# A change to a kernel

A Trainium2 kernel in Tile for eight cores. Each change is traced through the code before it is run; then its result is given, and at the end why.

## The inputs

From the reference program:

~~~python
kernel_name = 'mk_adj_resnorm_d2_adj_r2_54deed'
~~~

The reference program's inputs, by name, type and shape, before any split over the cores:

~~~text
x: bfloat16 [4096, 256]
adj: bfloat16 [4096, 4096]
L0_gnn_W: bfloat16 [256, 256]
L0_gnn_b: bfloat16 [256]
L1_gnn_W_sa: bfloat16 [256, 256]
L1_gnn_a_sa: bfloat16 [1, 512]
L1_gnn_W_gcnb: bfloat16 [256, 256]
L1_gnn_b_gcnb: bfloat16 [256]
L1_gnn_Wa: bfloat16 [1, 512]
L1_gnn_ba: bfloat16 [1]
L1_gnn_Wb: bfloat16 [1, 512]
L1_gnn_bb: bfloat16 [1]
~~~

## The kernel

This version passes the check below. Lines that stand in the diff are not repeated here, as marked.

~~~python
# ... lines 1 to 14 stand in the diff
    x, adj = ins["x"], ins["adj"]
    with ExitStack() as st:
# ... lines 17 to 31 stand in the diff
            return t
        def load_b(name, row, n):
# ... lines 34 to 56 stand in the diff
        nc.gpsimd.affine_select(out=ident[:], in_=ones[:], compare_op=A.is_equal, fill=0.0, base=0,
                                pattern=[[-1, 128]], channel_multiplier=1)
        onesF = sb.tile([128, 128], F32, name="onesF")
# ... lines 60 to 109 stand in the diff
                    j = wk.tile([128, 256], F32, name="junk")
                    nc.vector.scalar_tensor_tensor(out=j[:], in0=Wsa[:, c, :], scalar=1.0,
                                                   in1=aB[:, s * 256:(s + 1) * 256], op0=A.mult, op1=A.mult,
                                                   accum_out=vcol[:, c, s:s + 1])
                    dv = wk.tile([128, 128], F32, name="dv")
                    nc.vector.tensor_scalar(out=dv[:], in0=identF[:], scalar1=vcol[:, c, s:s + 1],
# ... lines 116 to 286 stand in the diff
~~~

## The check

Each version is built for the chip and then run in the instruction-level simulator with its race detector on. The run must end, and the outputs must be finite and agree with the reference within bounds. A version can fail by a data race, a semaphore race, a deadlock, NaN or inf, wrong values, a read of memory that it has not written, or a refusal by the build. The simulator fills memory that was never written with NaN and refuses most reads of bytes that still belong to an earlier tile. Tile gives a tile its slot at its first write; tiles of one tag take their slots in the order in which the code first writes them, while other ready work may be reordered; a deadlock over slots is found when the kernel is built.

## Change 1, to the kernel above

~~~diff
--- before.py
+++ after.py
@@ -1,14 +1,15 @@
 from contextlib import ExitStack
+import concourse.bass as bass
 import concourse.tile as tile
 from concourse import mybir
 F32 = mybir.dt.float32
 BF = mybir.dt.bfloat16
 A = mybir.AluOpType
 AF = mybir.ActivationFunctionType
+ET = mybir.EngineType
 GROUPS = [list(range(8))]
 def input_shard_spec():
-    rows = ("core_a", "core_b", "hbm")
-    return {"x": (rows, None), "adj": (rows, None)}
+    return {"adj": (("core_a", "core_b", "hbm"), None)}
 def kernel(tc, ins, outs):
     nc = tc.nc
     out = outs[0]
@@ -17,15 +18,17 @@
         sb = st.enter_context(tc.sbuf_pool(name="sb", bufs=1))
         wk = st.enter_context(tc.sbuf_pool(name="wk", bufs=2))
         ps = st.enter_context(tc.psum_pool(name="ps", bufs=2))
-        xg = sb.tile([128, 8, 4, 256], BF, name="xg")
         x1g = [sb.tile([128, 8, 2, 130], F32, name=f"x1g{h}") for h in range(2)]
         og = [sb.tile([128, 8, 256], BF, name=f"og{b}") for b in range(4)]
         nat = [sb.tile([128, 4096], BF, name=f"nat{b}") for b in range(4)]
+        xa = [sb.tile([128, 8, 256], BF, name=f"xa{b}") for b in range(4)]
         xo = sb.tile([128, 4, 256], BF, name="xo")
-        nc.sync.dma_start(out=nat[0][:], in_=adj[0:128, :])
-        nc.sync.dma_start(out=xo[:], in_=x.rearrange("(b p) f -> p b f", p=128))
-        for b in range(1, 4):
-            nc.sync.dma_start(out=nat[b][:], in_=adj[b * 128:(b + 1) * 128, :])
+        xv = x.rearrange("(r b p) f -> b p r f", r=8, b=4, p=128)
+        def load_adj(b, pieces):
+            w = 4096 // pieces
+            for k in range(pieces):
+                nc.sync.dma_start(out=nat[b][:, k * w:(k + 1) * w],
+                                  in_=adj[b * 128:(b + 1) * 128, k * w:(k + 1) * w])
         def load_w(name, ap):
             t = sb.tile([128, 2, 256], BF, name=name)
             nc.sync.dma_start(out=t[:], in_=ap.rearrange("(c p) f -> p c f", p=128))
@@ -34,23 +37,34 @@
             t = sb.tile([128, n], BF, name=name)
             nc.sync.dma_start(out=t[:], in_=row[:].partition_broadcast(128))
             return t
-        W0 = load_w("W0", ins["L0_gnn_W"])
-        b0 = load_b("b0", ins["L0_gnn_b"], 256)
-        Wsa = load_w("Wsa", ins["L1_gnn_W_sa"])
-        aB = load_b("aB", ins["L1_gnn_a_sa"][0, :], 512)
-        waB = load_b("waB", ins["L1_gnn_Wa"][0, :], 512)
-        wbB = load_b("wbB", ins["L1_gnn_Wb"][0, :], 512)
-        baB = load_b("baB", ins["L1_gnn_ba"], 1)
-        bbB = load_b("bbB", ins["L1_gnn_bb"], 1)
-        Wg = load_w("Wg", ins["L1_gnn_W_gcnb"])
-        wsaL = load_b("wsaL", ins["L1_gnn_W_sa"][255, :], 256)
-        wgL = load_b("wgL", ins["L1_gnn_W_gcnb"][255, :], 256)
-        bg = sb.tile([1, 256], BF, name="bg")
-        nc.sync.dma_start(out=bg[:], in_=ins["L1_gnn_b_gcnb"].rearrange("(o f) -> o f", o=1))
-        wcol = sb.tile([128, 2, 2], BF, name="wcol")
-        for k, nm in enumerate(("L1_gnn_Wa", "L1_gnn_Wb")):
-            nc.sync.dma_start(out=wcol[:, k, :], in_=ins[nm][0, 0:256].rearrange("(c p) -> p c", p=128),
-                              )
+        with tc.manual_schedule(engines={ET.SP}):
+            load_adj(0, 4)
+            load_adj(1, 2)
+            for b in range(4):
+                nc.sync.dma_start(out=xa[b][:], in_=xv[b])
+            load_adj(2, 2)
+            pid = nc.sync.partition_id()
+            nc.sync.dma_start(out=xo[:], in_=x[bass.ds(pid * 512, 512), :].rearrange("(b p) f -> p b f", p=128))
+            W0 = load_w("W0", ins["L0_gnn_W"])
+            b0 = load_b("b0", ins["L0_gnn_b"], 256)
+            Wsa = load_w("Wsa", ins["L1_gnn_W_sa"])
+            aB = load_b("aB", ins["L1_gnn_a_sa"][0, :], 512)
+            load_adj(3, 2)
+            Wg = load_w("Wg", ins["L1_gnn_W_gcnb"])
+            wgL = load_b("wgL", ins["L1_gnn_W_gcnb"][255, :], 256)
+            wsaL = load_b("wsaL", ins["L1_gnn_W_sa"][255, :], 256)
+            waB = load_b("waB", ins["L1_gnn_Wa"][0, :], 512)
+            wbB = load_b("wbB", ins["L1_gnn_Wb"][0, :], 512)
+            bab = sb.tile([128, 2], BF, name="bab")
+            nc.sync.dma_start(out=bab[:, 0:1], in_=ins["L1_gnn_ba"][:].partition_broadcast(128))
+            nc.sync.dma_start(out=bab[:, 1:2], in_=ins["L1_gnn_bb"][:].partition_broadcast(128))
+            bg = sb.tile([1, 256], BF, name="bg")
+            nc.sync.dma_start(out=bg[:], in_=ins["L1_gnn_b_gcnb"].rearrange("(o f) -> o f", o=1))
+            wcol = sb.tile([128, 2, 2], BF, name="wcol")
+            for k, nm in enumerate(("L1_gnn_Wa", "L1_gnn_Wb")):
+                nc.sync.dma_start(out=wcol[:, k, :], in_=ins[nm][0, 0:256].rearrange("(c p) -> p c", p=128))
+        zw = sb.tile([128, 512], BF, name="zw")
+        nc.vector.memset(zw[:], 0.0)
         ones = sb.tile([128, 128], BF, name="ones")
         nc.gpsimd.memset(ones[:], 1.0)
         ident = sb.tile([128, 128], BF, name="ident")
@@ -60,50 +74,70 @@
         nc.gpsimd.memset(onesF[:], 1.0)
         identF = sb.tile([128, 128], F32, name="identF")
         nc.gpsimd.tensor_copy(out=identF[:], in_=ident[:])
-        mhalf = sb.tile([128, 4], F32, name="mhalf")
+        mhalf = sb.tile([128, 1], F32, name="mhalf")
         nc.gpsimd.memset(mhalf[:], -0.5)
-        with tc.collective(replica_groups=GROUPS, sems=10,
-                           shared_outs=[t[:] for t in (xg, *x1g, *og)]) as cc:
-            def gather(k, dst, src):
-                pat = "R p f -> S p R f" if len(src.shape) == 2 else "R p b f -> S p R b f"
-                inc = cc.remote_dma_broadcast_einops(dst, src, remote_sem=cc.sems[k], repeat=pat)
-                cc.wait_inc(cc.sems[k], inc, acquire=[dst])
-            gather(0, xg[:], xo[:])
-            adjT = sb.tile([128, 32, 512], BF, name="adjT")
-            mask = sb.tile([128, 32, 512], BF, name="mask")
-            deg = sb.tile([128, 4], F32, name="deg")
-            dinv = sb.tile([128, 4], F32, name="dinv")
-            degp = sb.tile([128, 4], F32, name="degp")
-            Dd = sb.tile([128, 4, 128], BF, name="Dd")
-            Ds = sb.tile([128, 4, 128], BF, name="Ds")
-            ev = [0]
-            def transposes(b):
-                for g in range(4):
-                    tp = ps.tile([128, 8, 128], BF, name="tp", tag="tp", bufs=2)
-                    for k in range(8):
-                        nc.tensor.transpose(tp[:, k, :], nat[b][:, (g * 8 + k) * 128:(g * 8 + k + 1) * 128], ident[:])
-                    dst = adjT[:, g * 8:(g + 1) * 8, b * 128:(b + 1) * 128]
-                    if ev[0] % 3 == 2:
-                        nc.vector.tensor_copy(out=dst, in_=tp[:])
-                    else:
-                        nc.scalar.copy(out=dst, in_=tp[:])
-                    ev[0] += 1
-            for b in range(4):
-                with tc.high_priority():
-                    nc.vector.tensor_scalar(out=mask[:, b * 8:(b + 1) * 8, :].rearrange("p k i -> p (k i)"), in0=nat[b][:], scalar1=0.0, scalar2=0.0,
-                                            op0=A.not_equal, op1=A.add, accum_out=deg[:, b:b + 1])
-                    nc.vector.tensor_scalar(out=deg[:, b:b + 1], in0=deg[:, b:b + 1], scalar1=1.0,
-                                            scalar2=None, op0=A.max)
-                    nc.vector.reciprocal(out=dinv[:, b:b + 1], in_=deg[:, b:b + 1])
-                nc.vector.tensor_scalar(out=degp[:, b:b + 1], in0=deg[:, b:b + 1], scalar1=1.0,
-                                        scalar2=None, op0=A.add)
-                nc.vector.tensor_scalar(out=Dd[:, b, :], in0=ident[:], scalar1=degp[:, b:b + 1],
-                                        scalar2=None, op0=A.mult)
-                nc.vector.tensor_scalar(out=Ds[:, b, :], in0=ident[:], scalar1=deg[:, b:b + 1],
-                                        scalar2=None, op0=A.mult)
-                transposes(b)
-            vcol = sb.tile([128, 2, 2], F32, name="vcol")
-            vB = [sb.tile([128, 256], F32, name=f"vB{s}") for s in range(2)]
+        pl = [sb.tile([128, 2, 130], F32, name=f"pl{h}") for h in range(2)]
+        for h in range(2):
+            nc.gpsimd.memset(pl[h][:].bitcast(BF)[:, :, 255:256], 1.0)
+        Wsap = sb.tile([128, 2, 257], BF, name="Wsap")
+        nc.gpsimd.memset(Wsap[:, 0, 256:257], 0.0)
+        nc.gpsimd.tensor_copy(out=Wsap[:, 1, 256:257], in_=ident[:, 127:128])
+        adjT = sb.tile([128, 32, 512], BF, name="adjT")
+        mask = sb.tile([128, 32, 512], BF, name="mask")
+        deg = sb.tile([128, 4], F32, name="deg")
+        rdeg = sb.tile([128, 4], F32, name="rdeg")
+        degp = sb.tile([128, 4], F32, name="degp")
+        Dd = sb.tile([128, 4, 128], BF, name="Dd")
+        Ds = sb.tile([128, 4, 128], BF, name="Ds")
+        vcol = sb.tile([128, 2, 2], F32, name="vcol")
+        vB = [sb.tile([128, 256], F32, name=f"vB{s}") for s in range(2)]
+        Wgp = sb.tile([128, 2, 258], BF, name="Wgp")
+        x1 = sb.tile([128, 4, 256], BF, name="x1")
+        sl = sb.tile([128, 4], F32, name="sl")
+        pp = sb.tile([128, 4], F32, name="pp")
+        cab = sb.tile([128, 4, 2], F32, name="cab")
+        U = sb.tile([128, 4, 256], F32, name="U")
+        ev = [0]
+        def transposes(b):
+            for g in range(4):
+                tp = ps.tile([128, 8, 128], BF, name="tp", tag="tp", bufs=2)
+                for k in range(8):
+                    nc.tensor.transpose(tp[:, k, :], nat[b][:, (g * 8 + k) * 128:(g * 8 + k + 1) * 128], ident[:])
+                dst = adjT[:, g * 8:(g + 1) * 8, b * 128:(b + 1) * 128]
+                if ev[0] % 3 == 2:
+                    nc.vector.tensor_copy(out=dst, in_=tp[:])
+                else:
+                    nc.scalar.copy(out=dst, in_=tp[:])
+                ev[0] += 1
+        def degrees(b):
+            nc.vector.tensor_scalar(out=mask[:, b * 8:(b + 1) * 8, :].rearrange("p k i -> p (k i)"),
+                                    in0=nat[b][:], scalar1=0.0, scalar2=0.0,
+                                    op0=A.not_equal, op1=A.add, accum_out=deg[:, b:b + 1])
+            nc.vector.tensor_scalar(out=deg[:, b:b + 1], in0=deg[:, b:b + 1], scalar1=1.0,
+                                    scalar2=None, op0=A.max)
+            nc.vector.reciprocal(out=rdeg[:, b:b + 1], in_=deg[:, b:b + 1])
+            nc.vector.tensor_scalar(out=degp[:, b:b + 1], in0=deg[:, b:b + 1], scalar1=1.0,
+                                    scalar2=None, op0=A.add)
+            nc.vector.tensor_scalar(out=Dd[:, b, :], in0=ident[:], scalar1=degp[:, b:b + 1],
+                                    scalar2=None, op0=A.mult)
+            nc.vector.tensor_scalar(out=Ds[:, b, :], in0=ident[:], scalar1=deg[:, b:b + 1],
+                                    scalar2=None, op0=A.mult)
+        def layer0_agg(h):
+            agg = ps.tile([128, 2, 256], F32, name="agg", tag="agg", bufs=2)
+            for jb in range(4):
+                for r in range(8):
+                    for fb in range(2):
+                        nc.tensor.matmul(agg[:, fb, :], lhsT=xa[jb][:, r, fb * 128:(fb + 1) * 128],
+                                         rhs=adjT[:, r * 4 + jb, h * 256:(h + 1) * 256],
+                                         start=(jb == 0 and r == 0 and fb == 0), stop=False,
+                                         skip_group_check=True)
+            for fb in range(2):
+                for q in range(2):
+                    b = 2 * h + q
+                    nc.tensor.matmul(agg[:, fb, q * 128:(q + 1) * 128], lhsT=xo[:, b, fb * 128:(fb + 1) * 128],
+                                     rhs=Dd[:, b, :], start=False, stop=True, skip_group_check=True)
+            return agg
+        def v_vectors():
             for s in range(2):
                 pv = ps.tile([128, 256], F32, name="pv", tag="pj", bufs=3)
                 for c in range(2):
@@ -116,171 +150,214 @@
                                             scalar2=None, op0=A.mult)
                     nc.tensor.matmul(pv[:, c * 128:(c + 1) * 128], lhsT=onesF[:], rhs=dv[:], start=True, stop=True)
                 nc.vector.tensor_copy(out=vB[s][:], in_=pv[:])
-            Wsap = sb.tile([128, 2, 257], BF, name="Wsap")
-            Wgp = sb.tile([128, 2, 258], BF, name="Wgp")
-            nc.gpsimd.memset(Wsap[:, 0, 256:257], 0.0)
-            nc.gpsimd.tensor_copy(out=Wsap[:, 1, 256:257], in_=ident[:, 127:128])
+                m6 = wk.tile([128, 6], F32, name="v6")
+                m2 = wk.tile([128, 2], F32, name="v2")
+                nc.vector.bn_stats(out=m6[:], in_=vB[s][:])
+                nc.vector.bn_aggr(out=m2[:], in_=m6[:])
+                nc.vector.tensor_scalar(out=vB[s][:], in0=vB[s][:], scalar1=m2[:, 0:1], scalar2=None,
+                                        op0=A.subtract)
+        def derived_weights():
             for c in range(2):
                 nc.vector.tensor_tensor(out=Wsap[:, c, 0:256], in0=Wsa[:, c, :], in1=wsaL[:], op=A.subtract)
                 nc.vector.tensor_tensor(out=Wgp[:, c, 0:256], in0=Wg[:, c, :], in1=wgL[:], op=A.subtract)
                 for k, wB in enumerate((waB, wbB)):
                     nc.vector.tensor_tensor(out=Wgp[:, c, 256 + k:257 + k], in0=wcol[:, k, c:c + 1],
                                             in1=wB[:, 255:256], op=A.subtract)
-            x1 = sb.tile([128, 4, 256], BF, name="x1")
-            pl = [sb.tile([128, 2, 130], F32, name=f"pl{h}") for h in range(2)]
-            for h in range(2):
-                nc.gpsimd.memset(pl[h][:].bitcast(BF)[:, :, 255:256], 1.0)
-            sl = sb.tile([128, 4], F32, name="sl")
-            pp = sb.tile([128, 4], F32, name="pp")
-            cab = sb.tile([128, 4, 2], F32, name="cab")
+        def stats(u):
+            s6 = wk.tile([128, 6], F32, name="s6")
+            mv = wk.tile([128, 2], F32, name="mv", bufs=4)
+            rs = wk.tile([128, 1], F32, name="rs", bufs=4)
+            nc.vector.bn_stats(out=s6[:], in_=u)
+            nc.vector.bn_aggr(out=mv[:], in_=s6[:])
+            nc.vector.tensor_scalar(out=rs[:], in0=mv[:, 1:2], scalar1=1e-5, scalar2=None, op0=A.add)
+            nc.gpsimd.tensor_tensor(out=rs[:], in0=rs[:], in1=mhalf[:], op=A.pow)
+            return mv, rs
+        def dot(dst, a, wB):
+            j = wk.tile([128, 256], F32, name="junk")
+            nc.vector.scalar_tensor_tensor(out=j[:], in0=a, scalar=1.0, in1=wB,
+                                           op0=A.mult, op1=A.mult, accum_out=dst)
+        def norm(dst, u, mv, rs):
+            nc.vector.tensor_scalar(out=dst, in0=u, scalar1=mv[:, 0:1], scalar2=rs[:],
+                                    op0=A.subtract, op1=A.mult)
+        def layer0_rows(h, agg):
+            aT = wk.tile([128, 2, 256], BF, name="aT")
+            sts = []
+            for q in range(2):
+                b = 2 * h + q
+                cs = slice(q * 128, (q + 1) * 128)
+                (nc.scalar.copy if q == 0 else nc.vector.tensor_copy)(out=aT[:, :, cs], in_=agg[:, :, cs])
+                P = ps.tile([128, 256], F32, name="P", tag="pj", bufs=3)
+                nc.tensor.matmul(P[:], lhsT=Ds[:, b, :], rhs=b0[:], start=True, stop=False)
+                for c in range(2):
+                    nc.tensor.matmul(P[:], lhsT=aT[:, c, cs], rhs=W0[:, c, :], start=False, stop=(c == 1))
+                y = wk.tile([128, 256], F32, name="y")
+                nc.scalar.activation(out=y[:], in_=P[:], func=AF.Relu, scale=rdeg[:, b:b + 1])
+                nc.vector.tensor_tensor(out=U[:, b, :], in0=y[:], in1=xo[:, b, :], op=A.add)
+                sts.append(stats(U[:, b, :]))
+            for q in range(2):
+                b = 2 * h + q
+                mv, rs = sts[q]
+                sd = wk.tile([128, 1], F32, name="sd")
+                dot(sd[:], U[:, b, :], vB[1][:])
+                norm(pl[h][:, q, :].bitcast(BF)[:, 0:255], U[:, b, 0:255], mv, rs)
+                nc.vector.tensor_scalar(out=pl[h][:, q, 129:130], in0=sd[:], scalar1=rs[:], scalar2=-0.99,
+                                        op0=A.mult, op1=A.mult)
+                nc.scalar.activation(out=pl[h][:, q, 128:129], in_=pl[h][:, q, 129:130], func=AF.Exp,
+                                     scale=0.01 / 0.99)
+            return sts
+        def layer0_after(h, sts):
+            for q in range(2):
+                b = 2 * h + q
+                mv, rs = sts[q]
+                dot(sl[:, b:b + 1], U[:, b, :], vB[0][:])
+                nc.vector.tensor_scalar(out=sl[:, b:b + 1], in0=sl[:, b:b + 1], scalar1=rs[:], scalar2=None,
+                                        op0=A.mult)
+                dl = wk.tile([128, 128], F32, name="dv")
+                nc.vector.tensor_scalar(out=dl[:], in0=identF[:], scalar1=sl[:, b:b + 1], scalar2=None, op0=A.mult)
+                nc.tensor.matmul(slb[:, b * 128:(b + 1) * 128], lhsT=onesF[:], rhs=dl[:], start=True, stop=True)
+                nc.scalar.activation(out=pp[:, b:b + 1], in_=sl[:, b:b + 1], func=AF.Exp, scale=-0.01)
+        def own_terms(h, sts):
+            for q in range(2):
+                b = 2 * h + q
+                norm(x1[:, b, :], U[:, b, :], *sts[q])
+                dot(cab[:, b, 0:1], x1[:, b, :], waB[:, 256:512])
+                dot(cab[:, b, 1:2], x1[:, b, :], wbB[:, 256:512])
+                nc.vector.tensor_tensor(out=cab[:, b, :], in0=cab[:, b, :], in1=bab[:], op=A.add)
+        def edge_weights(h, ih):
+            ics = slice(ih * 256, (ih + 1) * 256)
+            for r in range(8):
+                for q in range(2):
+                    blk = r * 4 + 2 * h + q
+                    fl = x1g[h][:, r, q, 128:130]
+                    E = wk.tile([128, 256], BF, name="E", bufs=4)
+                    nc.scalar.activation(out=E[:], in_=slb[:, ics], func=AF.Exp, scale=-0.99, bias=fl[:, 1:2])
+                    nc.vector.tensor_tensor(out=mask[:, blk, ics], in0=E[:], in1=mask[:, blk, ics], op=A.min)
+                    if ih == 0:
+                        nc.vector.tensor_scalar(out=xa[2 * h + q][:, r, :],
+                                                in0=x1g[h][:, r, q, :].bitcast(BF)[:, 0:256], scalar1=fl[:, 0:1],
+                                                scalar2=None, op0=A.mult)
+        def agg_b(h):
+            for r in range(8):
+                for q in range(2):
+                    blk = r * 4 + 2 * h + q
+                    for c in range(2):
+                        nc.tensor.matmul(TB[c][:], lhsT=x1g[h][:, r, q, :].bitcast(BF)[:, c * 128:(c + 1) * 128],
+                                         rhs=adjT[:, blk, :], start=(h == 0 and r == 0 and q == 0),
+                                         stop=(h == 1 and r == 7 and q == 1))
+        def agg_a(t, h, lo, n):
+            for r in range(8):
+                for q in range(2):
+                    blk = r * 4 + 2 * h + q
+                    for c in range(2):
+                        nc.tensor.matmul(t[:, c, :], lhsT=xa[2 * h + q][:, r, c * 128:(c + 1) * 128],
+                                         rhs=mask[:, blk, lo * 128:(lo + n) * 128],
+                                         start=(h == 0 and r == 0 and q == 0 and c == 0),
+                                         stop=(h == 1 and r == 7 and q == 1), skip_group_check=True)
+        bT = sb.tile([128, 2, 512], BF, name="bT")
+        att = sb.tile([128, 4, 2], F32, name="att")
+        zb = sb.tile([128, 4, 256], F32, name="zb")
+        def rows_b(b):
+            cs = slice(b * 128, (b + 1) * 128)
+            P = ps.tile([128, 258], F32, name="Pb", tag="pj", bufs=3)
+            for c in range(2):
+                nc.tensor.matmul(P[:], lhsT=bT[:, c, cs], rhs=Wgp[:, c, :], start=(c == 0), stop=False,
+                                 skip_group_check=True)
+            nc.tensor.matmul(P[:, 0:256], lhsT=ones[0:1, :], rhs=bg[:], start=False, stop=True,
+                             skip_group_check=True)
+            nc.vector.tensor_tensor(out=att[:, b, :], in0=P[:, 256:258], in1=cab[:, b, :], op=A.add)
+            nc.scalar.activation(out=att[:, b, :], in_=att[:, b, :], func=AF.Tanh, scale=0.5)
+            nc.vector.tensor_scalar(out=att[:, b, :], in0=att[:, b, :], scalar1=0.5, scalar2=0.5,
+                                    op0=A.mult, op1=A.add)
+            nc.vector.tensor_scalar(out=zb[:, b, :], in0=P[:, 0:256], scalar1=att[:, b, 1:2], scalar2=None,
+                                    op0=A.mult)
+            nc.vector.tensor_tensor(out=att[:, b, 0:1], in0=att[:, b, 0:1], in1=pp[:, b:b + 1], op=A.mult)
+        aT1 = sb.tile([128, 2, 512], BF, name="aT1")
+        x2 = sb.tile([128, 4, 256], BF, name="x2")
+        outv = out.rearrange("(r b p) f -> b p r f", r=8, b=4, p=128)
+        def finish_rows(b, t, ts):
+            cs = slice(b * 128, (b + 1) * 128)
+            nc.scalar.copy(out=aT1[:, 0, cs], in_=t[:, 0, ts])
+            nc.vector.tensor_copy(out=aT1[:, 1, cs], in_=t[:, 1, ts])
+            P = ps.tile([128, 257], F32, name="Pa", tag="pj", bufs=3)
+            for c in range(2):
+                nc.tensor.matmul(P[:], lhsT=aT1[:, c, cs], rhs=Wsap[:, c, :], start=(c == 0), stop=(c == 1))
+            den = wk.tile([128, 1], F32, name="den")
+            nc.vector.tensor_scalar(out=den[:], in0=P[:, 256:257], scalar1=pp[:, b:b + 1], scalar2=1e-5,
+                                    op0=A.mult, op1=A.add)
+            nc.vector.reciprocal(out=den[:], in_=den[:])
+            nc.vector.tensor_tensor(out=den[:], in0=den[:], in1=att[:, b, 0:1], op=A.mult)
+            z = wk.tile([128, 256], F32, name="z")
+            nc.vector.scalar_tensor_tensor(out=z[:], in0=P[:, 0:256], scalar=den[:], in1=zb[:, b, :],
+                                           op0=A.mult, op1=A.add)
+            t1 = wk.tile([128, 256], F32, name="t1")
+            nc.scalar.activation(out=t1[:], in_=z[:], func=AF.Tanh, scale=0.5)
+            u = wk.tile([128, 256], F32, name="u")
+            nc.vector.scalar_tensor_tensor(out=u[:], in0=t1[:], scalar=0.5, in1=x1[:, b, :],
+                                           op0=A.mult, op1=A.add)
+            mv, rs = stats(u[:])
+            norm(x2[:, b, :], u[:], mv, rs)
+        with tc.collective(replica_groups=GROUPS, sems=6,
+                           shared_outs=[t[:] for t in (*x1g, *og)]) as cc, \
+                tc.manual_schedule(engines={ET.PE, ET.Pool}):
+            def gather(k, dst, src):
+                pat = "R p f -> S p R f" if len(src.shape) == 2 else "R p b f -> S p R b f"
+                inc = cc.remote_dma_broadcast_einops(dst, src, remote_sem=cc.sems[k], repeat=pat)
+                cc.wait_inc(cc.sems[k], inc, acquire=[dst])
+            def send_rows(b):
+                gather(2 + b, og[b][:], x2[:, b, :])
+                nc.sync.dma_start(out=outv[b], in_=og[b][:])
+            pw = ps.tile([128, 512], F32, name="pw", tag="slb", bufs=1)
+            for k in range(8):
+                nc.tensor.matmul(pw[:], lhsT=zw[:, 0:128], rhs=zw[:], start=True, stop=True)
             slb = ps.tile([128, 512], F32, name="slb", tag="slb", bufs=1)
-            def layernorm(u, dsts):
-                s6 = wk.tile([128, 6], F32, name="s6")
-                mv = wk.tile([128, 2], F32, name="mv")
-                rs = wk.tile([128, 1], F32, name="rs")
-                nc.vector.bn_stats(out=s6[:], in_=u[:])
-                nc.vector.bn_aggr(out=mv[:], in_=s6[:])
-                nc.vector.tensor_scalar(out=rs[:], in0=mv[:, 1:2], scalar1=1e-5, scalar2=None, op0=A.add)
-                nc.gpsimd.tensor_tensor(out=rs[:], in0=rs[:], in1=mhalf[:, 0:1], op=A.pow)
-                for dst, n in dsts:
-                    nc.vector.tensor_scalar(out=dst, in0=u[:, 0:n], scalar1=mv[:, 0:1], scalar2=rs[:],
-                                            op0=A.subtract, op1=A.mult)
-            for h in range(2):
-                agg = ps.tile([128, 2, 256], F32, name="agg", tag="agg", bufs=2)
-                for fb in range(2):
-                    for q in range(2):
-                        b = 2 * h + q
-                        nc.tensor.matmul(agg[:, fb, q * 128:(q + 1) * 128], lhsT=xo[:, b, fb * 128:(fb + 1) * 128],
-                                         rhs=Dd[:, b, :], start=(fb == 0 and q == 0), stop=False, skip_group_check=True)
-                for jb in range(4):
-                    for r in range(8):
-                        for fb in range(2):
-                            nc.tensor.matmul(agg[:, fb, :], lhsT=xg[:, r, jb, fb * 128:(fb + 1) * 128],
-                                             rhs=adjT[:, r * 4 + jb, h * 256:(h + 1) * 256],
-                                             start=False, stop=(jb == 3 and r == 7), skip_group_check=True)
-                aT = wk.tile([128, 2, 256], BF, name="aT")
-                for q in range(2):
-                    b = 2 * h + q
-                    cs = slice(q * 128, (q + 1) * 128)
-                    nc.scalar.copy(out=aT[:, :, cs], in_=agg[:, :, cs])
-                    P = ps.tile([128, 256], F32, name="P", tag="pj", bufs=3)
-                    nc.tensor.matmul(P[:], lhsT=Ds[:, b, :], rhs=b0[:], start=True, stop=False)
-                    for c in range(2):
-                        nc.tensor.matmul(P[:], lhsT=aT[:, c, cs], rhs=W0[:, c, :], start=False, stop=(c == 1))
-                    y = wk.tile([128, 256], F32, name="y")
-                    nc.scalar.activation(out=y[:], in_=P[:], func=AF.Relu, scale=dinv[:, b:b + 1])
-                    u = wk.tile([128, 256], F32, name="u")
-                    nc.vector.tensor_tensor(out=u[:], in0=y[:], in1=xo[:, b, :], op=A.add)
-                    layernorm(u, [(x1[:, b, :], 256), (pl[h][:, q, :].bitcast(BF)[:, 0:255], 255)])
-                    def dot(dst, wB):
-                        j = wk.tile([128, 256], F32, name="junk")
-                        nc.vector.scalar_tensor_tensor(out=j[:], in0=x1[:, b, :], scalar=1.0, in1=wB,
-                                                       op0=A.mult, op1=A.mult, accum_out=dst)
-                    sr = wk.tile([128, 1], F32, name="sr")
-                    dot(sr[:], vB[1][:])
-                    plf = pl[h][:, q, 128:130]
-                    nc.scalar.activation(out=plf[:, 0:1], in_=sr[:], func=AF.Exp, scale=-0.01)
-                    nc.vector.tensor_scalar(out=plf[:, 1:2], in0=sr[:], scalar1=-0.99, scalar2=None, op0=A.mult)
-                gather(4 + h, x1g[h][:], pl[h][:])
-                for q in range(2):
-                    b = 2 * h + q
-                    def dot(dst, wB):
-                        j = wk.tile([128, 256], F32, name="junk")
-                        nc.vector.scalar_tensor_tensor(out=j[:], in0=x1[:, b, :], scalar=1.0, in1=wB,
-                                                       op0=A.mult, op1=A.mult, accum_out=dst)
-                    dot(sl[:, b:b + 1], vB[0][:])
-                    dot(cab[:, b, 0:1], waB[:, 256:512])
-                    dot(cab[:, b, 1:2], wbB[:, 256:512])
-                    nc.vector.tensor_tensor(out=cab[:, b, 0:1], in0=cab[:, b, 0:1], in1=baB[:], op=A.add)
-                    nc.vector.tensor_tensor(out=cab[:, b, 1:2], in0=cab[:, b, 1:2], in1=bbB[:], op=A.add)
-                    nc.scalar.activation(out=pp[:, b:b + 1], in_=sl[:, b:b + 1], func=AF.Exp, scale=-0.01)
-                    dl = wk.tile([128, 128], F32, name="dv")
-                    nc.vector.tensor_scalar(out=dl[:], in0=identF[:], scalar1=sl[:, b:b + 1], scalar2=None, op0=A.mult)
-                    nc.tensor.matmul(slb[:, b * 128:(b + 1) * 128], lhsT=onesF[:], rhs=dl[:], start=True, stop=True)
+            transposes(0)
+            transposes(1)
+            degrees(0)
+            degrees(1)
+            agg0 = layer0_agg(0)
+            transposes(2)
+            s0 = layer0_rows(0, agg0)
+            v_vectors()
+            gather(0, x1g[0][:], pl[0][:])
+            transposes(3)
+            degrees(2)
+            degrees(3)
+            agg1 = layer0_agg(1)
+            layer0_after(0, s0)
+            TB = [ps.tile([128, 512], F32, name=f"TB{c}", tag="tp", bufs=2) for c in range(2)]
             for g in range(4):
                 nc.vector.tensor_scalar(out=mask[:, g * 8:(g + 1) * 8, :], in0=adjT[:, g * 8:(g + 1) * 8, :],
                                         scalar1=0.0, scalar2=None, op0=A.not_equal)
-            for h in range(2):
-                for r in range(8):
-                    for q in range(2):
-                        blk = r * 4 + 2 * h + q
-                        src = x1g[h][:, r, q, :].bitcast(BF)
-                        fl = x1g[h][:, r, q, 128:130]
-                        E = wk.tile([128, 512], BF, name="E", bufs=4)
-                        nc.scalar.activation(out=E[:], in_=slb[:], func=AF.Exp, scale=-0.99, bias=fl[:, 1:2])
-                        nc.vector.tensor_tensor(out=mask[:, blk, :], in0=E[:], in1=mask[:, blk, :], op=A.min)
-                        nc.vector.tensor_scalar(out=xg[:, r, 2 * h + q, :], in0=src[:, 0:256], scalar1=fl[:, 0:1],
-                                                scalar2=None, op0=A.mult)
-            TB = [ps.tile([128, 512], F32, name=f"TB{c}", tag="tp", bufs=2) for c in range(2)]
-            for h in range(2):
-                for r in range(8):
-                    for q in range(2):
-                        blk = r * 4 + 2 * h + q
-                        for c in range(2):
-                            nc.tensor.matmul(TB[c][:], lhsT=x1g[h][:, r, q, :].bitcast(BF)[:, c * 128:(c + 1) * 128],
-                                             rhs=adjT[:, blk, :], start=(h == 0 and r == 0 and q == 0),
-                                             stop=(h == 1 and r == 7 and q == 1))
-            bT = sb.tile([128, 2, 512], BF, name="bT")
+            s1 = layer0_rows(1, agg1)
+            gather(1, x1g[1][:], pl[1][:])
+            edge_weights(0, 0)
+            agg_b(0)
+            layer0_after(1, s1)
+            ta0 = ps.tile([128, 2, 256], F32, name="ta0", tag="agg", bufs=2)
+            agg_a(ta0, 0, 0, 2)
+            edge_weights(0, 1)
+            derived_weights()
+            own_terms(0, s0)
+            own_terms(1, s1)
+            agg_b(1)
+            edge_weights(1, 0)
             for c in range(2):
                 nc.scalar.copy(out=bT[:, c, :], in_=TB[c][:])
-            att = sb.tile([128, 4, 2], F32, name="att")
-            zb = sb.tile([128, 4, 256], F32, name="zb")
+            agg_a(ta0, 1, 0, 2)
+            edge_weights(1, 1)
             for b in range(4):
-                cs = slice(b * 128, (b + 1) * 128)
-                P = ps.tile([128, 258], F32, name="Pb", tag="pj", bufs=3)
-                for c in range(2):
-                    nc.tensor.matmul(P[:], lhsT=bT[:, c, cs], rhs=Wgp[:, c, :], start=(c == 0), stop=False,
-                                     skip_group_check=True)
-                nc.tensor.matmul(P[:, 0:256], lhsT=ones[0:1, :], rhs=bg[:], start=False, stop=True,
-                                 skip_group_check=True)
-                nc.vector.tensor_tensor(out=att[:, b, :], in0=P[:, 256:258], in1=cab[:, b, :], op=A.add)
-                nc.scalar.activation(out=att[:, b, :], in_=att[:, b, :], func=AF.Tanh, scale=0.5)
-                nc.vector.tensor_scalar(out=att[:, b, :], in0=att[:, b, :], scalar1=0.5, scalar2=0.5,
-                                        op0=A.mult, op1=A.add)
-                nc.vector.tensor_scalar(out=zb[:, b, :], in0=P[:, 0:256], scalar1=att[:, b, 1:2], scalar2=None,
-                                        op0=A.mult)
-                nc.vector.tensor_tensor(out=att[:, b, 0:1], in0=att[:, b, 0:1], in1=pp[:, b:b + 1], op=A.mult)
-            TA = [ps.tile([128, 512], F32, name=f"TA{c}", tag="agg", bufs=2) for c in range(2)]
-            for r in range(8):
-                for q in range(2):
-                    blk = r * 4 + q
-                    for c in range(2):
-                        nc.tensor.matmul(TA[c][:], lhsT=xg[:, r, q, c * 128:(c + 1) * 128], rhs=mask[:, blk, :],
-                                         start=(r == 0 and q == 0), stop=False, skip_group_check=True)
-            aT1 = sb.tile([128, 2, 512], BF, name="aT1")
-            x2 = sb.tile([128, 4, 256], BF, name="x2")
-            outv = out.rearrange("(r b p) f -> b p r f", r=8, b=4, p=128)
-            def finish_rows(b):
-                cs = slice(b * 128, (b + 1) * 128)
-                nc.scalar.copy(out=aT1[:, 0, cs], in_=TA[0][:, cs])
-                nc.vector.tensor_copy(out=aT1[:, 1, cs], in_=TA[1][:, cs])
-                P = ps.tile([128, 257], F32, name="Pa", tag="pj", bufs=3)
-                for c in range(2):
-                    nc.tensor.matmul(P[:], lhsT=aT1[:, c, cs], rhs=Wsap[:, c, :], start=(c == 0), stop=(c == 1))
-                den = wk.tile([128, 1], F32, name="den")
-                nc.vector.tensor_scalar(out=den[:], in0=P[:, 256:257], scalar1=pp[:, b:b + 1], scalar2=1e-5,
-                                        op0=A.mult, op1=A.add)
-                nc.vector.reciprocal(out=den[:], in_=den[:])
-                nc.vector.tensor_tensor(out=den[:], in0=den[:], in1=att[:, b, 0:1], op=A.mult)
-                z = wk.tile([128, 256], F32, name="z")
-                nc.vector.scalar_tensor_tensor(out=z[:], in0=P[:, 0:256], scalar=den[:], in1=zb[:, b, :],
-                                               op0=A.mult, op1=A.add)
-                t = wk.tile([128, 256], F32, name="t")
-                nc.scalar.activation(out=t[:], in_=z[:], func=AF.Tanh, scale=0.5)
-                u = wk.tile([128, 256], F32, name="u")
-                nc.vector.scalar_tensor_tensor(out=u[:], in0=t[:], scalar=0.5, in1=x1[:, b, :],
-                                               op0=A.mult, op1=A.add)
-                layernorm(u, [(x2[:, b, :], 256)])
-                gather(6 + b, og[b][:], x2[:, b, :])
-                nc.sync.dma_start(out=outv[b], in_=og[b][:])
-            for lo, n in ((0, 2), (2, 1), (3, 1)):
-                cs = slice(lo * 128, (lo + n) * 128)
-                for r in range(8):
-                    for q in range(2):
-                        blk = r * 4 + 2 + q
-                        for c in range(2):
-                            nc.tensor.matmul(TA[c][:, cs], lhsT=xg[:, r, 2 + q, c * 128:(c + 1) * 128],
-                                             rhs=mask[:, blk, cs], start=False, stop=(r == 7 and q == 1),
-                                             skip_group_check=True)
-                for b in range(lo, lo + n):
-                    finish_rows(b)
+                rows_b(b)
+            ta2 = ps.tile([128, 2, 128], F32, name="ta2", tag="agg", bufs=2)
+            ta3 = ps.tile([128, 2, 128], F32, name="ta3", tag="tp", bufs=2)
+            finish_rows(0, ta0, slice(0, 128))
+            send_rows(0)
+            agg_a(ta2, 0, 2, 1)
+            finish_rows(1, ta0, slice(128, 256))
+            send_rows(1)
+            agg_a(ta3, 0, 3, 1)
+            agg_a(ta2, 1, 2, 1)
+            finish_rows(2, ta2, slice(0, 128))
+            send_rows(2)
+            agg_a(ta3, 1, 3, 1)
+            finish_rows(3, ta3, slice(0, 128))
+            send_rows(3)
~~~

### Trace

1. The diff, in order:
 - Imports, and `input_shard_spec`: only `adj` stays sharded; `x` becomes whole.
 - Buffers: `xg` (shared) goes; four `xa` tiles [128,8,256] bf16 replace it and are loaded by DMA from `xv`.
 - Loads: put under `manual_schedule(engines={ET.SP})`; `adj` comes in pieces, `xo` through `partition_id`, `ba`/`bb` go into one tile `bab`.
 - `zw`, `mhalf` [128,1]; `pl`, `Wsap`, `Wgp` and other tiles are allocated earlier.
 - The body becomes functions: `transposes`, `degrees`, `layer0_agg`, `v_vectors` (now centring `vB`), `derived_weights`, `stats`, `dot`, `norm`, `layer0_rows`, `layer0_after`, `own_terms`, `edge_weights`, `agg_b`, `agg_a`, `rows_b`, `finish_rows`, `send_rows`.
 - The collective: `sems=6`, PE and Pool under manual schedule, warm-up tile `pw`, then a new call order.

2. Loads of `x`. `xv[b]` has dims p, r, f, so [128,8,256], and matches `xa[b]`. Row r·512+b·128+p meets `adjT` block r·4+b, which `layer0_agg` pairs with `xa[jb][:, r, ...]`. For core 7, `bass.ds(3584, 512)` ends at row 4096. `load_adj(0, 4)` writes columns 0:1024 through 3072:4096; with 2 pieces, 0:2048 and 2048:4096. All bytes of `nat` are covered.

3. PSUM: tp 2 + agg 2 + pj 3 + slb 1 = 8 banks of 2 KiB. `tp` is 8·128·2 = 2048 bytes, `agg` and `ta0` are 2·256·4 = 2048. Eight banks fit exactly.

4. Do the slots turn over under a fixed PE order? In tag `tp` there are sixteen transpose tiles, then TB0, TB1, then `ta3`. The TB copies into `bT` need only `agg_b(0)` and `agg_b(1)`, both ahead of `ta3`'s first matmul. In tag `agg` the order is agg0, agg1, ta0, ta2; `ta0` follows `layer0_rows(0, agg0)`, and `ta2` needs agg1 evacuated in `layer0_rows(1, agg1)`, which is earlier. Tag `slb` has `pw`, eight matmuls with no reader, then `slb`. No cycle in these.

5. Accumulation bits. `layer0_agg` sets start only at jb=r=fb=0. The Trainium skill's PSUM page says `first_mm` clears the bits of the whole bank on the written quadrants, so fb=1's first matmul overwrites and later ones add. The final `Dd` matmuls have start=False and add onto 128-column slices. `agg_a` starts only at h=r=q=c=0: c=1 overwrites on its first trip, and h=1 adds in the same bank. `ta2`, `ta3` and `ta0` are separate banks, so their interleaving clears nothing of each other. In `slb`, b=2 with start=True clears bits but not the data of b=0 and 1. These hold.

6. Is `slb` complete when read? `edge_weights(0,0)` reads columns 0:256, written by `layer0_after(0, s0)` before it. `edge_weights(0,1)` reads 256:512, after `layer0_after(1, s1)`. Same-bank PE writes against ScalarE reads are ordered by Tile's bank tracking. Closed.

7. `xa` is overwritten by `edge_weights` at ih=0. Its readers in `layer0_agg(1)` are traced before; h=0 rewrites `xa[0]`, `xa[1]`, h=1 rewrites `xa[2]`, `xa[3]`, each before its `agg_a(…, h, …)`. `mask` is junk output in `degrees`, then the 0/1 mask from `adjT` after `transposes(3)` and `degrees(3)`, then the min. The order is sound.

8. Semaphores: `gather(0)`, `gather(1)`, and `gather(2 + b)` for b=0..3 use indices 0..5, six in all, each once.

9. `mv` and `rs` have bufs=4. `s0` holds two, `s1` two; `own_terms` uses both before `finish_rows` asks for a fifth. `pl` bytes: bf16 0:255 by `norm`, 255 by the memset, floats 128 and 129 by ScalarE and VectorE. 128·2 = 256 bf16 end where float 128 starts, so nothing overlaps.

10. Centred dots. `rs·sum((U−m)·v)` equals `rs·sum(U·(v−mean v))`, so the raw-`U` dot with a centred `vB` gives the wanted value. `pl[...,129:130]` is sd·rs·(−0.99), and scale 0.01/0.99 turns it into exp(−0.01·s). The algebra is right provided `vB` holds the centred vector at the time.

11. Who writes `vB`, and when? The tiles come from `vB = [sb.tile([128, 256], F32, name=f"vB{s}") ...]`, which writes nothing. The only writers are in `v_vectors`: `nc.vector.tensor_copy(out=vB[s][:], in_=pv[:])` and the subtract. The calls in order are:
 `s0 = layer0_rows(0, agg0)`
 `v_vectors()`
 `gather(0, x1g[0][:], pl[0][:])`
 Inside `layer0_rows`, for q=0 (b=0): `dot(sd[:], U[:, b, :], vB[1][:])`. This `dot` is issued at once as a `scalar_tensor_tensor` with in1=`vB[1]`; it is not deferred. q=1 (b=1) reads it again.

12. Could reordering of VectorE save it, since VectorE is not in the manual set? Dependencies are recorded in traced order: at the read of `vB[1]` no write has been traced, so there is no edge from writer to reader. The later write in `v_vectors` becomes a write after a read and must follow both dots. In the old version the `vB` copies were traced ahead of the layer-0 loop; the removed block carried that order. For h=1, `layer0_rows(1, agg1)` comes after `v_vectors` and is fine; `layer0_after(0, s0)` with `vB[0]` also comes after. Only the two h=0 dots are hit.

13. What lies there: `vB[1]` takes its slot at first write, and no write precedes. Its 1024 bytes per partition have never been written, so the simulator holds NaN there or the access is rejected as unwritten. Were it carried on, `sd` would be NaN, then `pl[0]` float 129 and the exp in 128, and all cores would receive it.

14. Remaining places: `Wsap` column 256 is written by Pool, columns 0:256 in `derived_weights`, before `finish_rows`. `Wgp` and `cab` are written before `rows_b`; `pp` for all b by `layer0_after`. `bab` columns 0 and 1 are both loaded. These have their writers first.

15. Weighing: slots, bits, semaphores and shapes close. The dot on `vB[1]` in the first `layer0_rows` precedes every write to `vB[1]` on every schedule that keeps traced dependencies. The forecast is a refusal of a read of memory never written; NaN in the output would be only its downstream form.

Verdict before the run: it reads memory that it has not written, or goes out of bounds (chance of passing: 4 in 100).

### Result

The version read memory that it had not written, or went out of bounds.

~~~text
concourse.bass_interp.WorkerFailure: Worker process crashed during simulation: 1 (exit code 1), 2 (exit code 1), 3 (exit code 1), 4 (exit code 1), 5 (exit code 1), 6 (exit code 1), 7 (exit code 1), 8 (exit code 1)
Worker 1 raised RuntimeError: Attempt to read data for sbuf tensor vB1_192 (id: 51) accessed memory that's uninitialized
(The other workers' errors are in this exception's `raised`, and on stderr.)
~~~

## Trying a fix

Step 11 found it: the message's `vB1_192` is `vB[1]`, read as in1 by the `dot` in `layer0_rows(0, agg0)` ahead of `v_vectors()`. The repair must place both writers before that read; exchanging the two calls does so and keeps the centred dots.

~~~diff
--- before.py
+++ after.py
@@ -317,6 +317,6 @@
             agg0 = layer0_agg(0)
             transposes(2)
+            v_vectors()
             s0 = layer0_rows(0, agg0)
-            v_vectors()
             gather(0, x1g[0][:], pl[0][:])
             transposes(3)
~~~

Both `vB` tiles are now copied and centred before any dot is traced, so the reads wait for the writes. The fixed PE order takes the two `pv` tiles before the two `P` tiles in the three `pj` slots; each `pv` is freed by its VectorE copy, which needs only loaded weights, so no cycle arises. No tile is added. The remaining risk is a fault in the later gathers or values that the early stop hid, which seems small. Chance of passing: 88 in 100.

The patched version passed the check.

The run confirms that with `v_vectors()` first the program ends with right values; it was not run on a chip. The patch cures the fault. PE is in the manual set, so its order is fixed either way: the patch puts the `pv` matmuls ahead of the first `P` matmuls, where the failing version had them behind. By the code, a place before `transposes(2)` would also serve; it was not run. The forecast's "needs only loaded weights" is false: the copy also waits for matmuls on `onesF` and on `dv`, built from `identF`, which Pool fills.

## Why change 1 failed

The rule that decides the case comes from the Tile model: dependencies follow the access history in traced order. A read traced before any write gets no edge to a writer, and the later write must follow the read. Before the change, the inline copies into `vB` stood ahead of the layer-0 loop, so every dot had its writer first.

A chip would be harmed (not run there): by the code, `sd` for the first two row blocks would be computed from whatever SBUF held. It feeds columns 129 and, through the exp, 128 of `pl[0]`, which `gather(0, x1g[0][:], pl[0][:])` sends to every core's edge weights.

The trace in hindsight. The forecast was right, by the right cause. Steps 11 and 12 decided it, and both hold: call order, then the missing edge. Step 13 left open NaN or a refusal; the read itself was refused. The patched version differs from the failing one only in the place of `v_vectors()`, so the doubts closed in steps 3 to 10 on slots, accumulation bits, `slb` columns, six semaphores and the algebra met no fault under the check; that settles nothing about the chip.

To carry over. When inline code is turned into functions and called in a new order, list for each tile the call that first writes it and the call that first reads it. Allocation before the calls only makes the name available.
